# A change to a kernel

A Trainium2 kernel in raw Bass. Each change is traced through the code before it is run; then its result is given, and at the end why.

## The inputs

The reference program's inputs, by name, type and shape:

~~~text
x: float32 [6250, 256]
src: int32 [100000]
dst: int32 [100000]
edge_weight: float32 [100000]
L0_mix_W_qk: float32 [2, 256, 256]
L0_mix_b_qk: float32 [2, 256]
L0_mix_W_v: float32 [256, 256]
L0_mix_b_v: float32 [256]
L0_mix_gamma: float32 [256]
L0_mix_beta: float32 [256]
L0_ffn_gamma: float32 [256]
L0_ffn_beta: float32 [256]
L0_ffn_Wr: float32 [256, 8]
L0_ffn_br: float32 [8]
L0_ffn_W1: float32 [8, 256, 512]
L0_ffn_b1: float32 [8, 512]
L0_ffn_W2: float32 [8, 512, 256]
L0_ffn_b2: float32 [8, 256]
~~~

## The kernel

This version passes the check below. Parts that the changes do not touch are left out, as marked.

~~~python
from contextlib import ExitStack
import concourse.bass as bass
from concourse import mybir
F32 = mybir.dt.float32
BF16 = mybir.dt.bfloat16
I32 = mybir.dt.int32
U32 = mybir.dt.uint32
ALU = mybir.AluOpType
ACT = mybir.ActivationFunctionType
AX_X = mybir.AxisListType.X
P = 128
PI = 3.141592653589793
# ... lines 13 to 16 left out
def gnn_layer(nc, x, src, dst, edge_weight, W_qk, b_qk, W_v, b_v, bn_gamma, bn_beta,
              gamma, beta, Wr, br, W1, b1, W2, b2, out):
    N, D = x.shape
    NE = src.shape[0]
    NX, _, H = W1.shape
    KB = D // P
    NT = (N + P - 1) // P
    FULL = N // P
    TAIL = N - FULL * P
# ... lines 26 to 32 left out
    G = 4
    NOROW = 512.0
    LEVELS = 6
    NEWT = 2 * LEVELS
    FB = 4
    GRP = 4 * P
    STRIDE = N + P + 22
# ... lines 40 to 45 stand in the diff
    ctx = ExitStack()
    with ctx:
        def sb(name, shape, dt=F32):
            return ctx.enter_context(nc.sbuf_tensor(name, shape, dt))
        def sem(name):
            return ctx.enter_context(nc.semaphore(name))
# ... lines 52 to 57 left out
        send_d = dram("send_d", [(NX + 1) * STRIDE, DM])
# ... lines 59 to 82 left out
        x2_all = x_all
        xnT = R2[:, :].rearrange("p (k n) -> p k n", k=KB)
# ... lines 85 to 90 left out
        PT = prep(KB, D)
        lam = prep(KB, D)
        stats = prep(NT, 6)
        w1s = R3[:, 0:NX * KB * H].rearrange("p (e k h) -> p e k h", e=NX, k=KB)
# ... lines 95 to 122 left out
        col0b = chunk(D, dt=BF16)
        soft = Carve(R4)
# ... lines 125 to 137 stand in the diff
        moe = Carve(R2)
        b2B = moe(NX, D)
        w1c = [moe(KB, H) for _ in range(2)]
# ... lines 141 to 147 left out
        ident = sb("ident", [P, P])
        identb = sb("identb", [P, P], BF16)
        tri = sb("tri", [P, P])
        trib = sb("trib", [P, P], BF16)
        ones = sb("ones", [P, P])
        onesb = sb("onesb", [P, P], BF16)
# ... lines 154 to 161 left out
        sought_in = sb("sought_in", [P, G])
# ... lines 163 to 180 stand in the diff
        run_m = sb("run_m", [P, KB])
# ... lines 182 to 192 left out
        poff = sb("poff", [P, 1])
# ... lines 194 to 201 stand in the diff
        topf = sb("topf", [P, 4, 8])
        oh = sb("oh", [P, 2 * 4, NX])
        slotf = sb("slotf", [P, 2 * 4])
        sel = sb("sel", [P, 2 * 4, NX])
        mskb = sb("mskb", [P, 5, NX], BF16)
        slot8 = sb("slot8", [P, 4, NX])
        base8 = sb("base8", [P, NX])
        reg8 = sb("reg8", [P, NX])
        slot_now = [sb(f"slot_now{b}", [P, 2 * 4], U32) for b in range(2)]
        tokens = sb("tokens", [P, 4])
        padf = sb("padf", [P, NX])
        padu = sb("padu", [P, NX], U32)
        topd = sb("topd", [P, NT])
# ... lines 215 to 220 left out
        second = sb("second", [P, 2])
# ... lines 222 to 231 stand in the diff
        for n in ("const consts edges wload xld0 xld1 xld2 xld3 xld4 xld5 xld_tail sines cnt_ready poff_ready counts_own dve act pool pe recs_out ends_in "
# ... lines 233 to 243 stand in the diff
        def chain(eng, s):
            n = [0]
            def link(ins):
                n[0] += 1
                ins.then_inc(s, 1)
                eng.wait_ge(s, n[0])
            link.n = n
            return link
        def at_least(eng, s, v):
            if not isinstance(v, int) or v > 0:
                eng.wait_ge(s, v)
        def settle(eng):
            eng.sem_inc(S["dve_settled"] if eng is nc.vector else S["pool_settled"], 1)
        def bcast_row(ap, n):
            return ap.rearrange("(a n) -> a n", a=1).broadcast_to([P, n])
        sub, v1, v2, v3, lim, isj, sg, twin, dj, tgt, oth, cs, co, csb, cob, single, lastw = [fld[:, i, :] for i in range(17)]
# ... lines 260 to 265 stand in the diff
        NG12 = FULL // 4
        xg_src = x[0:FULL * P, :].rearrange("(t p) d -> p t d", p=P)
        @block.sync
        def _(sp):
            for i, c in enumerate(range(0, FULL, 8)):
                sp.dma_start(x_all[:, c:c + 8, :], xg_src[:, c:c + 8, :]).then_inc(S[f"xld{i}"], 16)
            sp.dma_start(x_all[0:TAIL, FULL, :], x[FULL * P:N, :]).then_inc(S["xld_tail"], 16)
# ... lines 273 to 282 stand in the diff
            sp.dma_start(theta, edge_weight.rearrange("(p l) -> p l", p=EP)).then_inc(S["edges"], 16)
            with nc.allow_non_contiguous_dma(reason="one column of a small vector"):
                sp.dma_start(b1c[:, :, :].rearrange("p e c -> p (e c)"), b1.rearrange("e (c p) -> p (e c)", p=P)).then_inc(S["b1_loaded"], 16)
            sp.wait_ge(S["recs_out"], 1)
            sp.dma_start(incl_out, incl[:, :]).then_inc(S["reserve"], 16)
            with nc.allow_non_contiguous_dma(reason="four words per partition"):
                sp.dma_start(ends_d, incl.rearrange("p (c l) -> p c l", l=BL)[:, :, BL - 1]).then_inc(S["reserve"], 16)
            sp.wait_ge(S["sines"], 2)
            sp.dma_start(rec_d.rearrange("(p l) r -> p (l r)", p=EP), rec.rearrange("p l r -> p (l r)")).then_inc(S["reserve"], 16)
            sp.wait_ge(S["reserve"], 48)
            sp.wait_ge(S["xn_ready"], NG12 + 1)
            sp.dma_start(ends, ends_d.rearrange("a b -> (a b)").rearrange("(o n) -> o n", o=1).broadcast_to([P, NB])).then_inc(S["ends_in"], 16)
            sp.wait_ge(S["bn_ok"], 1)
            sp.wait_ge(S["recs_in"], 2 * 16 * G)
            sp.wait_ge(S["rows_in"], 3 * 16 * G)
            for e in range(NX):
                if e:
                    sp.wait_ge(S["w_loaded"], 32 * e)
                sp.dma_start(w1s[:, e], W1[e].rearrange("(k p) h -> p k h", p=P)).then_inc(S["w_loaded"], 16)
                sp.dma_start(w2s[:, e], W2[e].rearrange("(k p) d -> p k d", p=P)).then_inc(S["w_loaded"], 16)
            sp.wait_ge(S["consts"], 1)
# ... lines 304 to 325 stand in the diff
                r = sp.value_load(ttab[0:1, 1, bass.ds(i, 1)], min_val=0, max_val=(NX + 1) * STRIDE - P)
                sp.dma_start(xm[b], send_d[bass.ds(r, P), :]).then_inc(S[f"xm{b}"], 16)
# ... lines 328 to 330 left out
            with sp.Fori(1, pairs) as k:
                for b in range(2):
                    sp.wait_ge(S["xmT_psum"], k * 2 + (b - 1))
                    sp.wait_ge(S["dest_ready"], k * 2 + (b - 1))
# ... lines 335 to 352 left out
        def _(pool):
# ... lines 354 to 427 left out
            def gather_steps(k):
# ... lines 429 to 437 left out
                for g in range(G):
                    nc.gpsimd.indirect_dma_start(
                        out=recs[:, g, :], out_offset=None, in_=rec_d,
                        in_offset=bass.IndirectOffsetOnAxis(ap=idx[:, 1, g:g + 1], axis=0)).then_inc(S["recs_in"], 16)
# ... lines 442 to 489 left out
            pool.sem_inc(S["B_ready"], 1)
            with pool.Fori(0, n) as k:
# ... lines 492 to 509 stand in the diff
                    out=send_d, out_offset=bass.IndirectOffsetOnAxis(ap=padu[:, e:e + 1], axis=0),
                    in_=zrow[:, :], in_offset=None).then_inc(S["pads"], 16)
            def send_back(i, b, k):
                at_least(pool, S[f"ysc{b}"], k * 16)
                pool.wait_ge(S["dest_ready"], i + 1)
                nc.gpsimd.tensor_copy(dest_now[b][:, :], dest_u[:, bass.ds(i, 1)]).then_inc(S["dest_copied"], 1)
                pool.wait_ge(S["dest_copied"], i + 1)
# ... lines 517 to 521 left out
            pool.wait_ge(S["tiles_ready"], 1)
# ... lines 523 to 529 left out
        def _(act):
# ... lines 531 to 537 stand in the diff
                    last = nc.scalar.activation(junk[:, g, :], ends, ACT.Sign, bias=sought[:, g:g + 1], scale=-1.0,
# ... lines 539 to 553 left out
            def exps(q, W=GRP):
# ... lines 555 to 557 left out
                for kb in range(KB):
                    last = nc.scalar.activation(ex[:, kb, 0:W], bank[2 + kb][:, 0:W], ACT.Exp,
                                                bias=ebias[:, kb:kb + 1], accum_out=gsum[:, kb:kb + 1])
# ... lines 561 to 590 left out
            def better(k, lv):
                into = Yt if lv < LEVELS - 1 else Jt
# ... lines 593 to 623 left out
                better(k, 5)
# ... lines 625 to 666 stand in the diff
                act.wait_ge(S["xmT_psum"], i + 1)
                nc.scalar.activation(xmT[b], bank[b][:, 0:D], ACT.Copy).then_inc(S["xmT_done"], 1)
            def moe_gelu(i, b):
                e = act.value_load(ttab[0:1, 0, bass.ds(i, 1)], min_val=0, max_val=NX - 1)
                at_least(act, S["y_psum"], i)
                for c in range(H // P):
                    if c % 2 == 0:
                        act.wait_ge(S["h_psum"], i * 2 + (c // 2 + 1))
                    last = nc.scalar.activation(hT[b][:, c, :], bank[2 + 2 * b + c // 2][:, (c % 2) * P:(c % 2 + 1) * P], ACT.Gelu,
                                                bias=b1c[:, bass.ds(e, 1), c])
# ... lines 677 to 682 left out
            act.wait_ge(S["tiles_ready"], 1)
# ... lines 684 to 705 left out
        def _(dve):
            link = chain(dve, S["dve"])
            TT, TS, STT = nc.vector.tensor_tensor, nc.vector.tensor_scalar, nc.vector.scalar_tensor_tensor
# ... lines 709 to 719 left out
            link(nc.vector.bn_aggr(mv[0:TAIL, FULL, :], stats[0:TAIL, FULL, :]))
            dve.sem_inc(S["xstats_ok"], 1)
            nc.vector.memset(run_m[:, :], -1e30)
# ... lines 723 to 729 stand in the diff
            def norm_rows(q, b, W=GRP):
                nt, r = (W + P - 1) // P, W % P or P
                at_least(dve, S["mix_psum"], q - 2)
# ... lines 733 to 764 left out
            def weighted_sum(q):
                dve.wait_ge(S["mix_psum"], q + 1)
                for kb in range(KB):
                    last = STT(Pacc[:, kb, :], Pacc[:, kb, :], alpha2[:, kb:kb + 1], bank[6][:, kb * D:(kb + 1) * D],
                               ALU.mult, ALU.add)
# ... lines 770 to 775 stand in the diff
                    weighted_sum(q - 1)
                turned_exps(q, TAIL if const and q == NG12 else GRP)
                if not const or q + 2 <= NG12:
# ... lines 779 to 804 left out
            nc.vector.tensor_copy(n_groups_i[:, :], small[0:1, 1:2]).then_inc(S["ngroups"], 1)
# ... lines 806 to 812 left out
            for kb in range(KB):
                last = TS(Pacc[:, kb, :], Pacc[:, kb, :], rsum[:, kb:kb + 1], None, ALU.mult)
# ... lines 815 to 823 stand in the diff
            link(last)
            for kb in range(KB):
                last = nc.vector.bn_stats(stats[:, kb, :], lam[:, kb, :])
# ... lines 827 to 831 left out
            dve.sem_inc(S["lamstats_ok"], 1)
# ... lines 833 to 838 left out
            for kb in range(KB):
                last = TS(bn[:, kb, :], lam[:, kb, :], bnb_c[:, kb:kb + 1], None, ALU.add)
            link(last)
            dve.sem_inc(S["bn_ok"], 1)
# ... lines 843 to 848 stand in the diff
            n = dve.value_load(n_groups_i[0:1, 0:1], min_val=1, max_val=4 * NE)
# ... lines 850 to 963 left out
                apply_m(n, g)
# ... lines 965 to 1093 stand in the diff
            nc.vector.tensor_copy(padu[:, :], padf[:, :]).then_inc(S["pads_ready"], 1)
            tl(TT(ntile[:, 0, :], base8[:, :], reg8[:, :], ALU.subtract))
# ... lines 1096 to 1113 left out
            dve.sem_inc(S["tiles_ready"], 1)
            dve.wait_ge(S["wexp_done"], 1)
            tl(TS(w_a[:, :], wexp[:, :], 1.0, None, ALU.add))
            tl(nc.vector.reciprocal(w_a[:, :], w_a[:, :]))
# ... lines 1118 to 1123 stand in the diff
                dve.wait_ge(S[f"xm{b}"], uses * 16 + 16)
                TS(second[:, b:b + 1], xm[b][:, D + 1:D + 2], tacc[:, 0, bass.ds(i, 1)], -float(N), ALU.is_equal,
                   ALU.mult).then_inc(S["second_own"], 1)
                dve.wait_ge(S["second_own"], i + 1)
                TT(dest_u[:, bass.ds(i, 1)], second[:, b:b + 1], xm[b][:, D:D + 1], ALU.add).then_inc(S["dest_ready"], 1)
# ... lines 1129 to 1139 left out
            def moe_step(i, b, k, left=3):
                const = isinstance(i, int)
# ... lines 1142 to 1171 left out
        def _(pe):
            link = chain(pe, S["pe"])
            mm, tr = nc.tensor.matmul, nc.tensor.transpose
# ... lines 1175 to 1207 left out
            def mix_step(q, b):
                const = isinstance(q, int)
# ... lines 1210 to 1237 left out
            for db in range(KB):
# ... lines 1239 to 1244 stand in the diff
            n = pe.value_load(n_groups_i[0:1, 0:1], min_val=1, max_val=4 * NE)
# ... lines 1246 to 1251 left out
            def apply_v(k, g):
                pe.wait_ge(S["M_done"], k * G + (g + 1))
# ... lines 1254 to 1340 left out
                apply_m(n, g)
# ... lines 1342 to 1407 stand in the diff
                pe.wait_ge(S[f"xm{b}"], uses * 16 + 16)
                at_least(pe, S["xmT_done"], i - 1)
# ... lines 1410 to 1431 left out
            def moe_step(i, b, k, left=3):
                const = isinstance(i, int)
# ... lines 1434 to 1466 left out
~~~

## The check

Each version is built for the chip and then run in the instruction-level simulator with its race detector on. The run must end, and the outputs must be finite and agree with the reference within bounds. A version can fail by a data race, a semaphore race, a deadlock, NaN or inf, wrong values, a read of memory that it has not written, or a refusal by the build. The simulator fills memory that was never written with NaN and refuses most reads of bytes that still belong to an earlier tile.

## Change 1, to the kernel above

~~~diff
--- before.py
+++ after.py
@@ -40,6 +40,8 @@
     MT = (2 * N + P - 1) // P + NX
     MT += MT % 2
     DM = D + 2
+    DC = D + 2 * NX
+    NXF = 4
     LEAST = ((2 * N + P - 1) // P + 1) // 2
     SPARE = 1
     assert EP * EL == NE and EL % BL == 0 and TAIL and D == 2 * P and H % P == 0
@@ -125,13 +127,14 @@
         xng = [soft(4, D) for _ in range(3)]
         wk, wv, Pacc, wq, wqT, bn = [soft(KB, D) for _ in range(6)]
         bvB = soft(D)
-        addrow = Pacc[:, 0, :]
-        addhi = Pacc[:, 1, 0:P].bitcast(BF16)
+        soft.at = 7184 - KB * D
+        addrow = Pacc.rearrange("p k d -> p (k d)")[:, 0:DC]
+        addhi = Pacc.rearrange("p k d -> p (k d)")[:, DC:DC + DC // 2].bitcast(BF16)
+        turned0 = soft(KB, D)
         late = Carve(R4)
         xt = [late(4, D) for _ in range(2)]
-        stg = [late(KB, GRP) for _ in range(2)]
-        xf = [late(4, DM) for _ in range(2)]
-        xfT = late(KB, GRP)
+        xf = [late(4, DM) for _ in range(NXF)]
+        assert late.at <= 7184 - KB * D
         fin = Carve(R3)
         ya = [fin(4, D) for _ in range(FB)]
         yc = [fin(4, D) for _ in range(FB)]
@@ -163,18 +166,21 @@
         seen = sb("seen", [P, 2, G])
         found = sb("found", [P, 3, G])
         Mrot = sb("Mrot", [P, KB, D])
-        comb = sb("comb", [P, KB, D])
+        comb = sb("comb", [P, KB, DC])
         small = sb("small", [P, 16])
         bq_c = sb("bq_c", [P, KB])
         bk_c = sb("bk_c", [P, KB])
         bng_c = sb("bng_c", [P, KB])
         bnb_c = sb("bnb_c", [P, KB])
-        gamB = sb("gamB", [P, D])
-        betB = sb("betB", [P, D])
+        gam_c = sb("gam_c", [P, KB])
+        bet_c = sb("bet_c", [P, KB])
         wr_s = sb("wr_s", [P, KB, NX])
+        wrg = sb("wrg", [P, KB, NX])
+        add_c = sb("add_c", [P, KB])
+        stdv = sb("stdv", [P, NT])
         brB = sb("brB", [P, NX])
         b1c = sb("b1c", [P, NX, H // P])
-        addparts = sb("addparts", [96, D], BF16)
+        addparts = sb("addparts", [96, DC], BF16)
         mv = sb("mv", [P, NT, 2])
         rstd = sb("rstd", [P, NT])
         nmr = sb("nmr", [P, NT])
@@ -194,8 +200,9 @@
         st2 = sb("st2", [P, 4, 6])
         mv2 = sb("mv2", [P, 4, 2])
         dev = sb("dev", [P, 4])
-        scl = sb("scl", [P, 4])
-        shift = sb("shift", [P, 4])
+        scl = sb("scl", [P, 2, 4])
+        shift = sb("shift", [P, 2, 4])
+        raw = sb("raw", [P, 2, 4, NX])
         lg = sb("lg", [P, 4, NX])
         top = sb("top", [P, 4, 8])
         topi = sb("topi", [P, 4, 8], U32)
@@ -222,10 +229,12 @@
         dest_now = [sb(f"dest_now{b}", [P, 1], U32) for b in range(2)]
         pairs_i = sb("pairs_i", [1, 2], I32)
         ttab = sb("ttab", [1, 2, MT], I32)
-        bank = [ctx.enter_context(nc.psum_tensor(f"bank{i}", [P, 512], F32)) for i in range(8)]
+        twin_banks = [ctx.enter_context(nc.psum_tensor(f"banks{i}", [P, 1024], F32)) for i in range(4)]
+        bank = [twin_banks[i // 2][:, 512 * (i % 2):512 * (i % 2) + 512] for i in range(8)]
+        sums = [twin_banks[i][:, :].rearrange("p (t n) -> p t n", t=2)[:, :, 0:DC] for i in range(3)]
         o1 = [bank[h][:, 0:2 * P].rearrange("p (c n) -> p c n", c=2) for h in range(2)]
         o2 = [bank[2 + h][:, 0:2 * P].rearrange("p (c n) -> p c n", c=2) for h in range(2)]
-        gb = [bank[5 + h][:, :].rearrange("p (c n) -> p c n", c=2) for h in range(2)]
+        gb = [bank[5 + h].rearrange("p (c n) -> p c n", c=2) for h in range(2)]
         TB, apV, misc = bank[4], bank[5], bank[7]
         apM = [bank[6][:, 0:D], bank[5][:, D:2 * D]]
         S = {}
@@ -233,11 +242,11 @@
                   "xn_ready xT_psum xT_done keys_psum ebias_ready exp_done exT_psum exT_done "
                   "mix_psum mix_acc LT_psum o1_psum W_done o2_psum Y_done V_psum V_done M_psum M_done "
                   "blk_seen rows_in pos_seen recs_in sought_next found_own flds_own flds_ready TB_psum marks_ready Lready B_own B_ready GT_psum GT_done Rt_ready ST_ready Y_ready D_psum D_done "
-                  "reserve ngroups comb_pe comb_dve parts_own x2_psum stg_done x2_done "
-                  "std_need std_done scl_ready z_ready xf_ready xfT_psum xfT_done lg_psum msk_ready rank_psum slot_ready "
-                  "w_loaded bias_loaded pads_ready pads zeros_out tiles_ready sc00 sc01 sc02 sc03 sc10 sc11 sc12 sc13 xt0 xt1 xm0 xm1 dest_ready dest_copied "
+                  "reserve ngroups combT_ok comb_pe comb_dve parts_own setup_own wrg_ok x2_psum x2_done "
+                  "std_need std_done scl_ready z_ready msk_ready rank_psum slot_ready b1_psum "
+                  "w_loaded bias_loaded pads_ready pads zeros_out tiles_ready sc0 sc1 sc2 sc3 w1_scaled xt0 xt1 xm0 xm1 dest_ready dest_copied "
                   "xmT_psum xmT_done w1_own b1_loaded h_psum hT_done y_psum y_done ysc0 ysc1 "
-                  "back0 back1 back2 back3 out0 out1 out2 out3 sum_a fin_done wexp_need wexp_done x_own r_own t_own tail_own tokens_next second_own "
+                  "back0 back1 back2 back3 out0 out1 out2 out3 sum_a fin_done wexp_need wexp_done x_own r_own t_own second_own "
                   "scan_ok angles_ok xstats_ok pn_ok pT_ok lamstats_ok bn_ok chunk_init_ok dve_settled pool_settled idx_set empty_group swap_ready swapped").split():
             S[n] = sem("s_" + n)
         block = ctx.enter_context(nc.Block())
@@ -260,6 +269,8 @@
         posA, posB = pos[:, 0, :], pos[:, 1, :]
         c_t, c_o, c_cs, c_co, c_last = [cur[:, i, :] for i in range(5)]
         PERF = 7
+        def sent_by(q, b):
+            return sum(16 * 2 * (4 if j < NG12 else 1) for j in range(q) if j % NXF == b)
         def over_tiles(v, nt):
             return v.rearrange("p (a d) -> p a d", a=1).broadcast_to([v.shape[0], nt, v.shape[1]])
         THIRD = (FULL // 4 - 3) // 9
@@ -273,10 +284,10 @@
             for dstt, s in ((wq, W_qk[0]), (wk, W_qk[1]), (wv, W_v)):
                 sp.dma_start(dstt, s.rearrange("(k p) e -> p k e", p=P)).then_inc(S["wload"], 16)
             sp.dma_start(wr_s[:, :, :], Wr.rearrange("(k p) e -> p k e", p=P)).then_inc(S["wload"], 16)
-            for dstt, s in ((bq_c, b_qk[0]), (bk_c, b_qk[1]), (bng_c, bn_gamma), (bnb_c, bn_beta)):
+            for dstt, s in ((bq_c, b_qk[0]), (bk_c, b_qk[1]), (bng_c, bn_gamma), (bnb_c, bn_beta), (gam_c, gamma), (bet_c, beta)):
                 with nc.allow_non_contiguous_dma(reason="one column of a small vector"):
                     sp.dma_start(dstt[:, :], s.rearrange("(k p) -> p k", p=P)).then_inc(S["wload"], 16)
-            for dstt, s, n in ((bvB, b_v, D), (gamB, gamma, D), (betB, beta, D), (brB, br, NX)):
+            for dstt, s, n in ((bvB, b_v, D), (brB, br, NX)):
                 sp.dma_start(dstt[:, :], bcast_row(s, n)).then_inc(S["wload"], 16)
             sp.dma_start(i_raw, src.rearrange("(p l) -> p l", p=EP)).then_inc(S["edges"], 16)
             sp.dma_start(j_raw, dst.rearrange("(p l) -> p l", p=EP)).then_inc(S["edges"], 16)
@@ -304,22 +315,17 @@
             for t in range(SPARE):
                 r = NX * STRIDE + t * P
                 sp.dma_start(send_d[r:r + P, :], zrow[:, :]).then_inc(S["zeros_out"], 16)
-            def load_x(q, b):
-                sp.dma_start(xt[b], x[bass.ds(q * GRP, GRP), :].rearrange("(t p) d -> p t d", p=P)).then_inc(S[f"xt{b}"], 16)
-            for b in range(2):
-                load_x(b, b)
-            with sp.Fori(1, NG12 // 2) as k:
-                for b in range(2):
-                    sp.wait_ge(S["xf_ready"], k * 2 + (b - 1))
-                    load_x(k * 2 + b, b)
-            sp.wait_ge(S["xf_ready"], NG12 - 1)
+            for q in range(NG12):
+                if q > 1:
+                    sp.wait_ge(S["x2_done"], 2 * (q - 2) + 2)
+                sp.dma_start(xt[q % 2], x[q * GRP:(q + 1) * GRP, :].rearrange("(t p) d -> p t d", p=P)).then_inc(S[f"xt{q % 2}"], 16)
+            sp.wait_ge(S["x2_done"], 2 * (NG12 - 2) + 2)
             sp.dma_start(xt[0][0:TAIL, 0, :], x[FULL * P:N, :]).then_inc(S["xt0"], 16)
-            sp.wait_ge(S["x2_psum"], NG12 + 1)
+            sp.wait_ge(S["x2_psum"], 2 * NG12 + 1)
             sp.dma_start(b2B, b2.rearrange("e h -> (e h)").rearrange("(o n) -> o n", o=1).broadcast_to([P, NX * D]).rearrange("p (e h) -> p e h", e=NX)).then_inc(S["bias_loaded"], 16)
             sp.wait_ge(S["tiles_ready"], 1)
-            for b in range(2):
-                for t in range(4):
-                    sp.wait_ge(S[f"sc{b}{t}"], 32 * (NG12 // 2 + (b == 0 and t == 0)))
+            for b in range(NXF):
+                sp.wait_ge(S[f"sc{b}"], sent_by(NG12 + 1, b))
             sp.wait_ge(S["pads"], 16 * NX)
             sp.wait_ge(S["zeros_out"], 16 * SPARE)
             def load_tile(i, b):
@@ -492,18 +498,18 @@
                 fields(k + 1)
                 gather_steps(k + 2)
                 gather_blocks(k + 3)
-            def scatter(q, b, nt=4, rows_=P):
+            def scatter(q, nt=4, rows_=P):
+                b = q % NXF
+                pool.wait_ge(S["z_ready"], q + 1)
                 pool.wait_ge(S["slot_ready"], q + 1)
-                settle(pool)
                 for t in range(nt):
                     for c in range(2):
                         nc.gpsimd.indirect_dma_start(
-                            out=send_d, out_offset=bass.IndirectOffsetOnAxis(ap=slot_now[b][0:rows_, c * 4 + t:c * 4 + t + 1], axis=0),
-                            in_=xf[b][0:rows_, t, :], in_offset=None).then_inc(S[f"sc{b}{t}"], 16)
-            with pool.Fori(0, NG12 // 2) as k:
-                for b in range(2):
-                    scatter(k * 2 + b, b)
-            scatter(NG12, 0, 1, TAIL)
+                            out=send_d, out_offset=bass.IndirectOffsetOnAxis(ap=slot_now[q % 2][0:rows_, c * 4 + t:c * 4 + t + 1], axis=0),
+                            in_=xf[b][0:rows_, t, :], in_offset=None).then_inc(S[f"sc{b}"], 16)
+            for q in range(NG12):
+                scatter(q)
+            scatter(NG12, 1, TAIL)
             pool.wait_ge(S["pads_ready"], 1)
             for e in range(NX):
                 nc.gpsimd.indirect_dma_start(
@@ -531,7 +537,7 @@
             eps, eps_sq = small[:, 0:1], small[:, 12:13]
             act.wait_ge(S["xstats_ok"], 1)
             act.wait_ge(S["consts"], 1)
-            nc.scalar.activation(rstd[:, :], mv[:, :, 1], ACT.Sqrt, bias=eps).then_inc(S["act"], 1)
+            nc.scalar.activation(stdv[:, :], mv[:, :, 1], ACT.Sqrt, bias=eps).then_inc(S["act"], 1)
             def search(k, gs):
                 at_least(act, S["sought_next"], k)
                 for g in gs:
@@ -625,42 +631,27 @@
             moved_GT(n)
             for g in range(G):
                 apply_v(n, g)
-            def stage(q, b, W=GRP):
-                at_least(act, S["x2_psum"], q - 1)
-                nc.scalar.activation(stg[b][:, :, 0:W], xnT[:, :, bass.ds(q * GRP, W)], ACT.Copy).then_inc(S["stg_done"], 1)
             def norms(q):
                 act.wait_ge(S["std_need"], q + 1)
                 nc.scalar.activation(dev[:, :], mv2[:, :, 1], ACT.Sqrt, bias=eps_sq, scale=1.0 + EPS).then_inc(S["std_done"], 1)
-            def normed(q, b, nt=4, r=P):
+            def normed(q, nt=4, r=P):
                 act.wait_ge(S["scl_ready"], q + 1)
+                if q >= NXF:
+                    act.wait_ge(S[f"sc{q % NXF}"], sent_by(q, q % NXF))
                 for t in range(nt):
-                    last = nc.scalar.activation(xt[b][0:r, t, :], x2_all[0:r, bass.ds(q * 4 + t, 1), :].rearrange("p a d -> p (a d)"),
-                                                ACT.Identity, bias=shift[0:r, t:t + 1], scale=scl[0:r, t:t + 1])
+                    last = nc.scalar.activation(xf[q % NXF][0:r, t, 0:D], x2_all[0:r, q * 4 + t, :], ACT.Identity,
+                                                bias=shift[0:r, q % 2, t:t + 1], scale=scl[0:r, q % 2, t:t + 1])
                 last.then_inc(S["z_ready"], 1)
-            def turned_xf(q, W=GRP):
-                act.wait_ge(S["xfT_psum"], q + 1)
-                for kb in range(KB):
-                    last = nc.scalar.activation(xfT[:, kb, 0:W], bank[2 + kb][:, 0:W], ACT.Copy)
-                last.then_inc(S["xfT_done"], 1)
-            act.wait_ge(S["comb_dve"], 4)
-            stage(0, 0)
-            stage(1, 1)
-            norms(0)
-            normed(0, 0)
-            stage(2, 0)
-            def route_step(q, b):
-                const = isinstance(q, int)
-                turned_xf(q, GRP if not const or q < NG12 else TAIL)
-                if not const or q < NG12:
-                    norms(q + 1)
-                    normed(q + 1, 1 - b, *((1, TAIL) if const and q + 1 == NG12 else (4, P)))
-                if not const or q + 3 <= NG12:
-                    stage(q + 3, 1 - b, TAIL if const and q + 3 == NG12 else GRP)
-            with act.Fori(0, NG12 // 2 - 2) as k:
-                for b in range(2):
-                    route_step(k * 2 + b, b)
-            for q in range(NG12 - 4, NG12 + 1):
-                route_step(q, q % 2)
+            def scale_expert(e):
+                act.wait_ge(S["b1_psum"], e + 1)
+                for kb in range(KB):
+                    last = nc.scalar.activation(w1s[:, e, kb, :], w1s[:, e, kb, :], ACT.Copy, scale=gam_c[:, kb:kb + 1])
+                last.then_inc(S["w1_scaled"], 1)
+            for q in range(NG12 + 1):
+                norms(q)
+                normed(q, *((4, P) if q < NG12 else (1, TAIL)))
+                if 2 <= q < 2 + NX:
+                    scale_expert(q - 2)
             act.wait_ge(S["wexp_need"], 1)
             nc.scalar.activation(wexp[:, :], topd[:, :], ACT.Exp).then_inc(S["wexp_done"], 1)
             def moe_in(i, b):
@@ -723,7 +714,7 @@
             nc.vector.memset(ssum[:, :], 0.0)
             link(nc.vector.memset(Pacc, 0.0))
             dve.wait_ge(S["act"], 1)
-            link(nc.vector.reciprocal(rstd[:, :], rstd[:, :]))
+            link(nc.vector.reciprocal(rstd[:, :], stdv[:, :]))
             link(STT(nmr[:, :], mv[:, :, 0], -1.0, rstd[:, :], ALU.mult, ALU.mult))
             base = link.n[0]
             PERM = 5
@@ -770,6 +761,9 @@
                 last.then_inc(S["mix_acc"], 1)
             dve.wait_ge(S["consts"], 1)
             dve.wait_ge(S["wload"], 16 * 12)
+            for kb in range(KB):
+                last = TS(wrg[:, kb, :], wr_s[:, kb, :], gam_c[:, kb:kb + 1], None, ALU.mult)
+            last.then_inc(S["wrg_ok"], 1)
             def mix_step(q, b):
                 const = isinstance(q, int)
                 if not const or q > 0:
@@ -815,9 +809,9 @@
             link(last)
             dve.sem_inc(S["pn_ok"], 1)
             dve.wait_ge(S["pe"], 2)
-            link(nc.vector.tensor_copy(PT, bank[0][:, :].rearrange("p (a b) -> p a b", a=KB)))
+            link(nc.vector.tensor_copy(PT, bank[0].rearrange("p (a b) -> p a b", a=KB)))
             dve.sem_inc(S["pT_ok"], 1)
-            link(nc.vector.tensor_copy(wqT, bank[1][:, :].rearrange("p (a b) -> p a b", a=KB)))
+            link(nc.vector.tensor_copy(wqT, bank[1].rearrange("p (a b) -> p a b", a=KB)))
             dve.wait_ge(S["pe"], 3)
             for kb in range(KB):
                 last = TT(lam[:, kb, :], bank[2][:, kb * D:(kb + 1) * D], bvB[:, :], ALU.add)
@@ -843,6 +837,27 @@
             for kb in range(KB):
                 last = nc.vector.tensor_copy(Mrot[:, kb, kb * P:(kb + 1) * P], ident[:, :])
             link(last)
+            pl = chain(dve, S["parts_own"])
+            pl(nc.vector.memset(addrow[:, D + NX:DC], 0.0))
+            pl(nc.vector.memset(addparts[:, :], 0.0))
+            dve.wait_ge(S["pe"], 4)
+            pl(nc.vector.tensor_copy(add_c[:, :], bank[3][:, 2 * NX:2 * NX + KB]))
+            for kb in range(KB):
+                last = STT(comb[:, kb, D + NX:DC], bank[3][:, 0:NX], -1.0 / D, wrg[:, kb, :], ALU.mult, ALU.add)
+            pl(last)
+            dve.sem_inc(S["setup_own"], 1)
+            pl(TT(brB[:, :], bank[3][:, NX:2 * NX], brB[:, :], ALU.add))
+            nc.vector.tensor_copy(comb[:, :, 0:D], bank[0].rearrange("p (a b) -> p a b", a=KB))
+            pl(nc.vector.tensor_copy(turned0, bank[1].rearrange("p (a b) -> p a b", a=KB)))
+            pl(nc.vector.tensor_copy(addrow[:, 0:D], bank[2][:, 0:D]))
+            dve.wait_ge(S["pe"], 5)
+            pl(nc.vector.tensor_copy(addrow[:, D:D + NX], bank[2][:, D:D + NX]))
+            for i in range(3):
+                part = addparts[32 * i:32 * i + 1, :]
+                pl(nc.vector.tensor_copy(addhi, addrow))
+                pl(nc.vector.tensor_copy(part, addhi[32 * i:32 * i + 1, :]))
+                if i < 2:
+                    pl(TT(addrow, addrow, addhi, ALU.subtract))
             dve.sem_inc(S["chunk_init_ok"], 1)
             dve.sem_inc(S["M_done"], 1)
             dve.wait_ge(S["empty_group"], 1)
@@ -965,129 +980,99 @@
             dve.wait_ge(S["recs_in"], n * (16 * G) + 2 * 16 * G)
             dve.wait_ge(S["rows_in"], n * (16 * G) + 3 * 16 * G)
             dve.wait_ge(S["Y_ready"], n + 1)
+            dve.wait_ge(S["M_done"], n * G + (G + 1))
+            TT(turned0, turned0, Mrot[:, :, :], ALU.add).then_inc(S["combT_ok"], 1)
             dve.wait_ge(S["comb_pe"], 1)
-            nc.vector.tensor_copy(comb[:, :, :], bank[0][:, :].rearrange("p (a b) -> p a b", a=KB)).then_inc(S["comb_dve"], 1)
-            nc.vector.tensor_copy(addrow, bank[2][:, 0:D]).then_inc(S["comb_dve"], 1)
-            dve.wait_ge(S["comb_dve"], 2)
-            pl = chain(dve, S["parts_own"])
-            pl(nc.vector.memset(addparts[:, :], 0.0))
-            for i in range(3):
-                part = addparts[32 * i:32 * i + 1, :]
-                pl(nc.vector.tensor_copy(addhi, addrow))
-                pl(nc.vector.tensor_copy(part, addhi[32 * i:32 * i + 1, :]))
-                if i < 2:
-                    pl(TT(addrow, addrow, addhi, ALU.subtract))
-            TT(comb[:, :, :], comb[:, :, :], bank[1][:, :].rearrange("p (a b) -> p a b", a=KB), ALU.add)\
-                .then_inc(S["comb_dve"], 1)
+            TT(comb[:, :, 0:D], comb[:, :, 0:D], bank[0].rearrange("p (a b) -> p a b", a=KB), ALU.add).then_inc(S["comb_dve"], 1)
+            dve.wait_ge(S["comb_pe"], 2)
+            nc.vector.tensor_copy(comb[:, :, D:D + NX], bank[3][:, 0:KB * NX].rearrange("p (a e) -> p a e", a=KB)).then_inc(S["comb_dve"], 1)
             nc.vector.memset(mskb[:, :, :], 0.0)
             nc.vector.memset(topd[:, :], 0.0)
             nc.vector.memset(mv2[:, :, :], 1.0)
-            nc.vector.tensor_copy(base8[:, :], reg8[:, :]).then_inc(S["comb_dve"], 1)
-            dve.wait_ge(S["comb_dve"], 4)
-            def own(s, q, per, i):
-                dve.wait_ge(S[s], q * per + i)
-                settle(dve)
-            def sum_rows(q, b, uses, nt=4, r=P):
-                dve.wait_ge(S["x2_psum"], q + 1)
-                dve.wait_ge(S[f"xt{b}"], uses * 16 + 16)
-                for h in range((nt + 1) // 2):
+            xl = chain(dve, S["x_own"])
+            xl(nc.vector.tensor_copy(base8[:, :], reg8[:, :]))
+            def sum_rows(q, nt=4, r=P):
+                b = q % 2
+                halves = range((nt + 1) // 2)
+                dve.wait_ge(S[f"xt{b}"], (q // 2) * 16 + 16)
+                for h in halves:
                     m = min(2, nt - 2 * h)
-                    last = TT(x2_all[0:r, bass.ds(q * 4 + 2 * h, m), :],
-                              bank[h][0:r, 0:m * D].rearrange("p (t d) -> p t d", t=m), xt[b][0:r, 2 * h:2 * h + m, :], ALU.add)
-                last.then_inc(S["x2_done"], 1)
-                dve.wait_ge(S["x2_done"], q + 1)
-                settle(dve)
+                    dve.wait_ge(S["x2_psum"], 2 * q + h + 1)
+                    ps = sums[(2 * q + h) % 3]
+                    TT(raw[0:r, b, 2 * h:2 * h + m, :], ps[0:r, 0:m, D + NX:DC],
+                       stdv[0:r, q * 4 + 2 * h:q * 4 + 2 * h + m].rearrange("p (t a) -> p t a", a=1).broadcast_to([r, m, NX]), ALU.mult)
+                    last = TT(x2_all[0:r, q * 4 + 2 * h:q * 4 + 2 * h + m, :], ps[0:r, 0:m, 0:D], xt[b][0:r, 2 * h:2 * h + m, :], ALU.add)
+                xl(last)
+                for h in halves:
+                    m = min(2, nt - 2 * h)
+                    TT(raw[0:r, b, 2 * h:2 * h + m, :], raw[0:r, b, 2 * h:2 * h + m, :], sums[(2 * q + h) % 3][0:r, 0:m, D:D + NX],
+                       ALU.add).then_inc(S["x2_done"], 1)
                 for t in range(nt):
-                    last = nc.vector.bn_stats(st2[0:r, t, :], x2_all[0:r, bass.ds(q * 4 + t, 1), :].rearrange("p a d -> p (a d)"))
-                last.then_inc(S["x_own"], 1)
-                own("x_own", q, 3, 1)
+                    last = nc.vector.bn_stats(st2[0:r, t, :], x2_all[0:r, q * 4 + t, :])
+                xl(last)
                 for t in range(nt):
                     last = nc.vector.bn_aggr(mv2[0:r, t, :], st2[0:r, t, :])
                 last.then_inc(S["std_need"], 1)
             def norm_scales(q):
                 dve.wait_ge(S["std_done"], q + 1)
-                nc.vector.reciprocal(scl[:, :], dev[:, :]).then_inc(S["x_own"], 1)
-                own("x_own", q, 3, 2)
-                STT(shift[:, :], mv2[:, :, 0], -1.0, scl[:, :], ALU.mult, ALU.mult).then_inc(S["scl_ready"], 1)
-            def norm_gain(q, b, nt=4, r=P):
-                if not isinstance(q, int) or q > 0:
-                    TS(tokens[:, :], tokens[:, :], float(GRP), None, ALU.add).then_inc(S["tokens_next"], 1)
-                dve.wait_ge(S["z_ready"], q + 1)
-                TT(xt[b][0:r, 0:nt, :], xt[b][0:r, 0:nt, :], over_tiles(gamB[0:r, :], nt), ALU.mult).then_inc(S["x_own"], 1)
-            def norm_out(q, b, uses, nt=4, r=P):
-                own("x_own", q, 3, 3)
-                at_least(dve, S["tokens_next"], q)
-                for t in range(nt):
-                    at_least(dve, S[f"sc{b}{t}"], uses * 32)
-                nc.vector.tensor_copy(xf[b][0:r, 0:nt, D], tokens[0:r, 0:nt])
-                TT(xf[b][0:r, 0:nt, 0:D], xt[b][0:r, 0:nt, :], over_tiles(betB[0:r, :], nt), ALU.add).then_inc(S["xf_ready"], 1)
-            def choose(q, b, nt=4, r=P):
-                dve.wait_ge(S["lg_psum"], q + 1)
-                TT(lg[0:r, 0:nt, :], bank[4][0:r, 0:nt * NX].rearrange("p (t e) -> p t e", t=nt), over_tiles(brB[0:r, :], nt),
-                   ALU.add).then_inc(S["r_own"], 1)
-                own("r_own", q, 8, 1)
+                if q > 1:
+                    dve.wait_ge(S["z_ready"], q - 1)
+                xl(nc.vector.reciprocal(scl[:, q % 2, :], dev[:, :]))
+                STT(shift[:, q % 2, :], mv2[:, :, 0], -1.0, scl[:, q % 2, :], ALU.mult, ALU.mult).then_inc(S["scl_ready"], 1)
+            def choose(q, nt=4, r=P):
+                b, v = q % NXF, raw[0:r, q % 2, 0:nt, :]
+                if nt < 4:
+                    xl(nc.vector.memset(mskb[:, :, :], 0.0))
+                xl(TT(lg[0:r, 0:nt, :], v, scl[0:r, q % 2, 0:nt].rearrange("p (t a) -> p t a", a=1).broadcast_to([r, nt, NX]), ALU.mult))
+                xl(TT(lg[0:r, 0:nt, :], lg[0:r, 0:nt, :], over_tiles(brB[0:r, :], nt), ALU.add))
                 for t in range(nt):
                     last = nc.vector.max(top[0:r, t, :], lg[0:r, t, :])
-                last.then_inc(S["r_own"], 1)
-                own("r_own", q, 8, 2)
+                xl(last)
                 for t in range(nt):
                     last = nc.vector.max_index(topi[0:r, t, :], top[0:r, t, :], lg[0:r, t, :])
-                last.then_inc(S["r_own"], 1)
-                own("r_own", q, 8, 3)
-                TT(topd[0:r, bass.ds(q * 4, nt)], top[0:r, 0:nt, 1], top[0:r, 0:nt, 0], ALU.subtract)
-                nc.vector.tensor_copy(topf[0:r, 0:nt, :], topi[0:r, 0:nt, :]).then_inc(S["r_own"], 1)
-                own("r_own", q, 8, 4)
+                xl(last)
+                TT(topd[0:r, q * 4:q * 4 + nt], top[0:r, 0:nt, 1], top[0:r, 0:nt, 0], ALU.subtract)
+                xl(nc.vector.tensor_copy(topf[0:r, 0:nt, :], topi[0:r, 0:nt, :]))
                 for c in range(2):
                     last = TT(oh[0:r, c * 4:c * 4 + nt, :], over_tiles(col0[0:r, 0:NX], nt),
                               topf[0:r, 0:nt, c:c + 1].broadcast_to([r, nt, NX]), ALU.is_equal)
-                last.then_inc(S["r_own"], 1)
-                own("r_own", q, 8, 5)
+                xl(last)
+                TT(mskb[0:r, 0:nt, :], oh[0:r, 0:nt, :], oh[0:r, 4:4 + nt, :], ALU.add).then_inc(S["msk_ready"], 1)
+                if q >= NXF:
+                    dve.wait_ge(S[f"sc{b}"], sent_by(q, b))
+                TS(xf[b][0:r, 0:nt, D], tokens[0:r, 0:nt], float(q * GRP), None, ALU.add)
                 nc.vector.tensor_copy(xf[b][0:r, 0:nt, D + 1], topf[0:r, 0:nt, 0])
-                TT(mskb[0:r, 0:nt, :], oh[0:r, 0:nt, :], oh[0:r, 4:4 + nt, :], ALU.add).then_inc(S["msk_ready"], 1)
-            def place_rows(q, b, nt=4, r=P):
+            def place_rows(q, nt=4, r=P):
                 dve.wait_ge(S["rank_psum"], q + 1)
-                TT(slot8[0:r, 0:nt, :], bank[5][0:r, 0:nt * NX].rearrange("p (t e) -> p t e", t=nt),
-                   over_tiles(base8[0:r, :], nt), ALU.add).then_inc(S["r_own"], 1)
-                own("r_own", q, 8, 6)
-                TT(base8[:, :], bank[5][:, 4 * NX:5 * NX], base8[:, :], ALU.add)
+                xl(TT(slot8[0:r, 0:nt, :], bank[6][0:r, 0:nt * NX].rearrange("p (t e) -> p t e", t=nt),
+                      over_tiles(base8[0:r, :], nt), ALU.add))
+                TT(base8[:, :], bank[6][:, 4 * NX:5 * NX], base8[:, :], ALU.add)
                 for c in range(2):
                     last = TT(sel[0:r, c * 4:c * 4 + nt, :], oh[0:r, c * 4:c * 4 + nt, :], slot8[0:r, 0:nt, :], ALU.mult)
-                last.then_inc(S["r_own"], 1)
-                own("r_own", q, 8, 7)
+                xl(last)
                 for c in range(2):
                     last = nc.vector.tensor_reduce(slotf[0:r, c * 4:c * 4 + nt], sel[0:r, c * 4:c * 4 + nt, :], AX_X, ALU.add)
-                last.then_inc(S["r_own"], 1)
-                own("r_own", q, 8, 8)
+                xl(last)
+                if q > 1:
+                    dve.wait_ge(S[f"sc{(q - 2) % NXF}"], sent_by(q - 1, (q - 2) % NXF))
                 for c in range(2):
-                    last = nc.vector.tensor_copy(slot_now[b][0:r, c * 4:c * 4 + nt], slotf[0:r, c * 4:c * 4 + nt])
+                    last = nc.vector.tensor_copy(slot_now[q % 2][0:r, c * 4:c * 4 + nt], slotf[0:r, c * 4:c * 4 + nt])
                 last.then_inc(S["slot_ready"], 1)
-            def group_step(q, b, uses):
-                n_ = (1, TAIL) if isinstance(q, int) and q + 1 == NG12 else (4, P)
-                m_ = (1, TAIL) if isinstance(q, int) and q == NG12 else (4, P)
-                more = not isinstance(q, int) or q < NG12
-                if more:
-                    sum_rows(q + 1, 1 - b, uses, *n_)
+            def group(q):
+                return (4, P) if q < NG12 else (1, TAIL)
+            sum_rows(0)
+            norm_scales(0)
+            for q in range(NG12 + 1):
+                if q < NG12:
+                    sum_rows(q + 1, *group(q + 1))
+                if q > 0:
+                    place_rows(q - 1, *group(q - 1))
+                if q < NG12:
                     norm_scales(q + 1)
-                if m_[0] < 4:
-                    nc.vector.memset(mskb[:, :, :], 0.0).then_inc(S["tail_own"], 1)
-                    dve.wait_ge(S["tail_own"], 1)
-                choose(q, b, *m_)
-                if more:
-                    norm_gain(q + 1, 1 - b, *n_)
-                place_rows(q, b, *m_)
-                if more:
-                    norm_out(q + 1, 1 - b, uses, *n_)
-            sum_rows(0, 0, 0)
-            norm_scales(0)
-            norm_gain(0, 0)
-            norm_out(0, 0, 0)
-            for q in range(2):
-                group_step(q, q % 2, (q + 1) // 2)
-            with dve.Fori(1, NG12 // 2 - 1) as k:
-                for b in range(2):
-                    group_step(k * 2 + b, b, k + b)
-            for q in range(NG12 - 2, NG12 + 1):
-                group_step(q, q % 2, (q + 1) // 2)
+                choose(q, *group(q))
+            place_rows(NG12, *group(NG12))
+            dve.wait_ge(S["b1_psum"], NX)
+            TT(b1c[:, :, :].rearrange("p e c -> p (e c)"), bank[7][:, 0:NX * (H // P)], b1c[:, :, :].rearrange("p e c -> p (e c)"), ALU.add)
             dve.sem_inc(S["wexp_need"], 1)
             tl = chain(dve, S["t_own"])
             tl(TS(padf[:, :], base8[:, :], prow[:, :], None, ALU.add))
@@ -1118,6 +1103,7 @@
             tl(TT(w_b[:, :], w_a[:, :], wexp[:, :], ALU.mult))
             dve.wait_ge(S["bias_loaded"], 16)
             dve.wait_ge(S["w_loaded"], 16 * 2 * NX)
+            dve.wait_ge(S["w1_scaled"], NX)
             def expert_of(i):
                 return dve.value_load(ttab[0:1, 0, bass.ds(i, 1)], min_val=0, max_val=NX - 1)
             def destinations(i, b, uses):
@@ -1239,6 +1225,33 @@
                 for kb in range(KB):
                     last = mm(bank[2][:, db * D:(db + 1) * D], PT[:, kb, db * P:(db + 1) * P], wv[:, kb, :],
                               start=(kb == 0), stop=(kb == KB - 1))
+            last.then_inc(S["pe"], 1)
+            pe.wait_ge(S["bn_ok"], 1)
+            pe.wait_ge(S["wrg_ok"], 1)
+            for kb in range(KB):
+                mm(bank[3][:, 0:NX], ones[:, :], wrg[:, kb, :], start=(kb == 0), stop=(kb == KB - 1))
+            for kb in range(KB):
+                mm(bank[3][:, NX:2 * NX], bet_c[:, kb:kb + 1].broadcast_to([P, P]), wr_s[:, kb, :], start=(kb == 0), stop=(kb == KB - 1))
+            for rb in range(KB):
+                for kb in range(KB):
+                    mm(bank[3][:, 2 * NX + rb:2 * NX + rb + 1], bn[:, kb, rb * P:(rb + 1) * P], bq_c[:, kb:kb + 1],
+                       start=(kb == 0), stop=(kb == KB - 1))
+            for ib in range(KB):
+                for kb in range(KB):
+                    mm(bank[0][:, ib * D:(ib + 1) * D], wqT[:, kb, ib * P:(ib + 1) * P], bn[:, kb, :],
+                       start=(kb == 0), stop=(kb == KB - 1))
+            for rb in range(KB):
+                for kb in range(KB):
+                    mm(bank[1][:, rb * D:(rb + 1) * D], bn[:, kb, rb * P:(rb + 1) * P], wqT[:, kb, :],
+                       start=(kb == 0), stop=(kb == KB - 1))
+            for kb in range(KB):
+                last = mm(bank[2][:, 0:D], bq_c[:, kb:kb + 1].broadcast_to([P, P]), bn[:, kb, :],
+                          start=(kb == 0), stop=(kb == KB - 1))
+            last.then_inc(S["pe"], 1)
+            pe.wait_ge(S["setup_own"], 1)
+            for a in range(KB):
+                last = mm(bank[2][:, D:D + NX], add_c[:, a:a + 1].broadcast_to([P, P]), comb[:, a, D + NX:DC],
+                          start=(a == 0), stop=(a == KB - 1))
             last.then_inc(S["pe"], 1)
             pe.wait_ge(S["chunk_init_ok"], 1)
             pe.wait_ge(S["empty_group"], 1)
@@ -1342,66 +1355,55 @@
             pe.wait_ge(S["M_done"], n * G + (G + 1))
             for a in range(KB):
                 for b in range(KB):
-                    tr(bank[0][:, b * D + a * P:b * D + (a + 1) * P], Mrot[:, a, b * P:(b + 1) * P], ident[:, :])
+                    last = tr(bank[0][:, b * D + a * P:b * D + (a + 1) * P], Mrot[:, a, b * P:(b + 1) * P], ident[:, :])
+            last.then_inc(S["comb_pe"], 1)
+            pe.wait_ge(S["combT_ok"], 1)
             for ib in range(KB):
-                for kb in range(KB):
-                    mm(bank[1][:, ib * D:(ib + 1) * D], wqT[:, kb, ib * P:(ib + 1) * P], bn[:, kb, :],
-                       start=(kb == 0), stop=(kb == KB - 1))
-            for kb in range(KB):
-                last = mm(bank[2][:, 0:D], bq_c[:, kb:kb + 1].broadcast_to([P, P]), bn[:, kb, :],
-                          start=(kb == 0), stop=(kb == KB - 1))
+                for a in range(KB):
+                    last = mm(bank[3][:, ib * NX:(ib + 1) * NX], turned0[:, a, ib * P:(ib + 1) * P], comb[:, a, D + NX:DC],
+                              start=(a == 0), stop=(a == KB - 1))
             last.then_inc(S["comb_pe"], 1)
-            pe.wait_ge(S["comb_dve"], 4)
-            def sum_pe(q, b, nt=4, r=P, halves=(0, 1)):
-                for h in halves:
-                    if h == 0:
-                        pe.wait_ge(S["stg_done"], q + 1)
-                        at_least(pe, S["x2_done"], q)
-                    m = min(2, nt - 2 * h)
-                    if m <= 0:
-                        continue
-                    mm(bank[h][0:r, 0:m * D].rearrange("p (t d) -> p t d", t=m), onesb[0:96, 0:r], over_tiles(addparts[:, :], m),
-                       start=True, stop=False)
-                    for t in range(2 * h, 2 * h + m):
-                        for kb in range(KB):
-                            last = mm(bank[h][0:r, (t % 2) * D:(t % 2 + 1) * D], stg[b][:, kb, t * P:t * P + r], comb[:, kb, :],
-                                      start=False, stop=(kb == KB - 1 and t == 2 * h + m - 1))
-                    if t == nt - 1:
-                        last.then_inc(S["x2_psum"], 1)
-            def router_pe(q, b, nt=4, r=P):
-                pe.wait_ge(S["xf_ready"], q + 1)
-                for kb in range(KB):
-                    for t in range(nt):
-                        last = tr(bank[2 + kb][:, t * P:t * P + r], xf[b][0:r, t, kb * P:(kb + 1) * P], ident[0:r, 0:r])
-                last.then_inc(S["xfT_psum"], 1)
-                pe.wait_ge(S["xfT_done"], q + 1)
-                for t in range(nt):
+            pe.wait_ge(S["comb_dve"], 2)
+            def sum_pe(q, h, nt=4, r=P):
+                j = 2 * q + h
+                if j > 2:
+                    pe.wait_ge(S["x2_done"], j - 2)
+                for t in range(2 * h, min(2 * h + 2, nt)):
+                    into = sums[j % 3][0:r, t % 2, :]
+                    mm(into, onesb[0:96, 0:r], addparts[:, :], start=True, stop=False)
                     for kb in range(KB):
-                        last = mm(bank[4][0:r, t * NX:(t + 1) * NX], xfT[:, kb, t * P:t * P + r], wr_s[:, kb, :],
-                                  start=(kb == 0), stop=(kb == KB - 1))
-                last.then_inc(S["lg_psum"], 1)
+                        at = q * GRP + t * P
+                        last = mm(into, xnT[:, kb, at:at + r], comb[:, kb, :], start=False, stop=(kb == KB - 1))
+                last.then_inc(S["x2_psum"], 1)
             def rank_pe(q):
                 pe.wait_ge(S["msk_ready"], q + 1)
-                mm(bank[5][:, 0:5 * NX], trib[:, :], mskb[:, :, :].rearrange("p t e -> p (t e)"), start=True, stop=False)
+                mm(bank[6][:, 0:5 * NX], trib[:, :], mskb[:, :, :].rearrange("p t e -> p (t e)"), start=True, stop=False)
                 for t in range(4):
-                    last = mm(bank[5][:, (t + 1) * NX:5 * NX].rearrange("p (t e) -> p t e", e=NX), onesb[:, :],
+                    last = mm(bank[6][:, (t + 1) * NX:5 * NX].rearrange("p (t e) -> p t e", e=NX), onesb[:, :],
                               mskb[:, t:t + 1, :].broadcast_to([P, 4 - t, NX]), start=False, stop=(t == 3))
                 last.then_inc(S["rank_psum"], 1)
+            def bias_through(e):
+                pe.wait_ge(S["w_loaded"], 32 * (e + 1))
+                for c in range(H // P):
+                    for kb in range(KB):
+                        last = mm(bank[7][:, e * (H // P) + c:e * (H // P) + c + 1], w1s[:, e, kb, c * P:(c + 1) * P],
+                                  bet_c[:, kb:kb + 1], start=(kb == 0), stop=(kb == KB - 1))
+                last.then_inc(S["b1_psum"], 1)
             sum_pe(0, 0)
+            sum_pe(0, 1)
+            sum_pe(1, 0)
             sum_pe(1, 1)
-            with pe.Fori(0, NG12 // 2 - 1) as k:
-                for b in range(2):
-                    router_pe(k * 2 + b, b)
-                    sum_pe(k * 2 + (b + 2), b, halves=(0,))
-                    rank_pe(k * 2 + b)
-                    sum_pe(k * 2 + (b + 2), b, halves=(1,))
-            for q in range(NG12 - 2, NG12 + 1):
-                router_pe(q, q % 2, *((4, P) if q < NG12 else (1, TAIL)))
-                if q + 2 == NG12:
-                    sum_pe(NG12, 0, 1, TAIL)
+            for q in range(NG12 + 1):
+                if q + 2 <= NG12:
+                    sum_pe(q + 2, 0, *((4, P) if q + 2 < NG12 else (1, TAIL)))
+                if q < NX:
+                    bias_through(q)
+                if q + 2 < NG12:
+                    sum_pe(q + 2, 1)
                 rank_pe(q)
             pe.wait_ge(S["tiles_ready"], 1)
             pe.wait_ge(S["w_loaded"], 16 * 2 * NX)
+            pe.wait_ge(S["w1_scaled"], NX)
             def expert_of(i):
                 return pe.value_load(ttab[0:1, 0, bass.ds(i, 1)], min_val=0, max_val=NX - 1)
             def turn_x(i, b, uses):
~~~

### Trace

1. Hunks in order.
- Constants: DC = D + 2·NX, NXF = 4.
- R4: addrow/addhi move inside Pacc, turned0 sits at 6672, xf gets four slots, stg and xfT go.
- sb tensors: comb and addparts widen; gam_c, bet_c, wrg, add_c, stdv, raw appear; scl and shift get two slots.
- PSUM: four two-bank tensors, bank views, three `sums`.
- Semaphores: combT_ok, setup_own, wrg_ok, b1_psum, w1_scaled, sc0..sc3 added.
- SP: two more column loads, two fewer row loads, unrolled xt loads, new sc waits.
- Pool: unrolled scatter with a z_ready wait.
- ACT: stdv, norm straight into xf, scaling of w1s.
- DVE: wrg, setup block, new comb finish, sum_rows/choose/place_rows, update of b1c.
- PE: setup products in banks 0 to 3, comb products, sums in banks 0 to 5, rank in bank 6, bias in bank 7.

2. Space. xng takes 3072 words, six tiles of 512 reach 6144, bvB reaches 6400, and turned0 is 6672..7184. Late: 2·1024 + 4·4·258 = 6176, below 6672, so the assert holds. The old late total was also 7184. With NX = 8, DC = 272 and addhi ends at word 408 of Pacc's 512. Removing gamB and betB frees more than the small additions take.

3. wload: 3 + 1 + 6 + 2 = 12 transfers, matching `16 * 12`.

4. Algebra. Bank 3 gives column sums of wrg, and `-1.0 / D` centres them. Then x·wrgc = stdv·(xn·wrgc), because centred columns remove the mean. Comb columns D..D+NX hold comb·wrgc, and addrow's hold add·wrgc. `raw` adds these, scl multiplies, and brB gains beta·Wr. turned0 = bnᵀwqT has rows r, Mrot has the same rows, and PE transposes Mrot for comb. The two forms agree.

5. PSUM sums. `into` is 272 fp32 columns in one bank, below 512. j uses pair j%3. For j = 3, `x2_done >= 1` means j = 0 was consumed; j = 4 needs 2; j = 24 needs 22. DVE increments in its second loop, after all reads of that pair. The pairs cover banks 0..5, rank uses 6 and bias 7, so no two meet.

6. Do the steps deadlock? xld0..xld5 with groups of eight suggest FULL = 48, NG12 = 12. PE starts j = 0, 1, 2, then j = 3 after sum_rows(0). At q = 0 it issues j = 4, bias 0, j = 5 (needs x2_done 3 from sum_rows(1)), then rank 0 after choose(0). DVE q = 1 runs sum_rows(2) on j = 4, 5, then place_rows(0). ACT normed(4) needs scatter 0, whose slots came at DVE q = 1. At q = 12 the tail runs one half. The order advances throughout.

7. scl and shift reuse: norm_scales(q) waits z_ready q−1, which is normed(q−2). dev is read before std_need for the next group. slot_now[q%2] waits on scatter q−2. xf slot q%4 waits `sent_by(q, b)` in both ACT and DVE. sc counts are exact, because scatter(q) cannot begin until after those waits.

8. xt: SP waits 2(q−2)+2, both halves of q−2. xt0 gets 6 + 1 loads, and the tail waits 6·16+16. b2B waits x2_psum 25 = 2·12 + 1, the last reader of xnT.

9. mskb: choose(q) follows place_rows(q−1), which waited rank_psum q, so PE has finished reading. The tail memset has the same cover.

10. w1s: bias_through waits 32(e+1), ACT scales after b1_psum e+1, and DVE and PE wait w1_scaled 8. SP serialises expert loads, so the counts are unambiguous.

11. Setup block. Which bank does PE write after setup_own? DVE does `dve.sem_inc(S["setup_own"], 1)`, then brB from bank 3, comb from bank 0, turned0 from bank 1, then `pl(nc.vector.tensor_copy(addrow[:, 0:D], bank[2][:, 0:D]))`. Only after that does it wait `S["pe"], 5`. PE waits only setup_own, then runs `mm(bank[2][:, D:D + NX], ...)`. Columns 256..263 and columns 0..255 lie in the same 2 KiB bank and the same quadrants. Nothing makes the PE write wait for the DVE read, and nothing makes the read wait for the write. The Trainium skill's PSUM page says any TensorE write and VectorE access to one bank × quadrant must be ordered even at disjoint columns, else PSUM_COLLISION. In a usual timing the two tiny products likely finish while DVE copies banks 0 and 1, but that is no order. The finding stands: an unordered bank conflict.

12. b1c. DVE now does `TT(b1c..., bank[7]..., b1c..., ALU.add)` after waiting only `b1_psum`. The bytes come from SP's DMA, which increments b1_loaded. b1_psum depends on w_loaded, a later DMA on the same queue, and the skill's DMA page says completion is not FIFO per issuing engine. No printed line waits on b1_loaded. Its waits stand in lines left out; if that wait is on ACT after tiles_ready, it does not order this DVE read and write with the DMA. The printed text cannot settle it.

13. DVE to ACT on b1c: the add precedes the tl chain in DVE's in-order queue, and ACT reads after tiles_ready. That direction is ordered.

14. Comb finish: DVE reads bank 0 while PE writes bank 3, which are separate banks. PE's sums wait `comb_dve` 2, after both reads. Mrot has two readers and no writer there.

15. Weighing. The pipeline counts, space and algebra close. Two orderings do not: bank 2 in setup (printed, dependent on whether disjoint columns in one bank are reported) and b1c against its load (dependent on left-out waits). Both are unordered accesses, and bank 2 would be met first. A pass would need the detector to accept bank 2 on timing or bytes. The forecast is a data race.

Verdict before the run: it fails with a data race (chance of passing: 40 in 100).

### Result

The version failed with a data race.

~~~text
PsumBankConflict: PSUM bank conflict (core 0): DVE READ(banks1) and the earlier PE WRITE(banks1) both use PSUM bank 2, partitions 0-31, and nothing orders them: the earlier instruction is PE instruction #380 and engine DVE is only synchronized with PE instructions through #378.
Prior Instruction I-4626 :  PE Matmult out=[dt.float32@banks1_set+256:[[1024, 128], [1, 8]]] in=[dt.float32@comb_set+536:[[544, 128], [1, 8]], dt.float32@add_c_set+1:[[2, 128], [0, 128]]] start_tensor_calc=False stop_tensor_calc=True tile_size=(128, 128) tile_position=(0, 0)  update:S[s_pe]++1
Current Instruction I-2454 : DVE TensorCopy wait:S[s_parts_own]>=6 out=[dt.float32@R4_set+4096:[[7184, 128], [1, 256]]] in=[dt.float32@banks1_set:[[1024, 128], [1, 256]]]  update:S[s_parts_own]++1
  Fil
~~~

## Trying a fix

Step 11 found it: DVE's I-2454, the `addrow[:, 0:D]` copy, against PE's I-4626, #380, writing `banks1` from column 256. `setup_own` must follow that read. Step 12's unguarded `b1c` update likely has the same gap; it gets a wait on `b1_loaded`.

~~~diff
--- before.py
+++ after.py
@@ -846,9 +846,9 @@
                 last = STT(comb[:, kb, D + NX:DC], bank[3][:, 0:NX], -1.0 / D, wrg[:, kb, :], ALU.mult, ALU.add)
             pl(last)
-            dve.sem_inc(S["setup_own"], 1)
             pl(TT(brB[:, :], bank[3][:, NX:2 * NX], brB[:, :], ALU.add))
             nc.vector.tensor_copy(comb[:, :, 0:D], bank[0].rearrange("p (a b) -> p a b", a=KB))
             pl(nc.vector.tensor_copy(turned0, bank[1].rearrange("p (a b) -> p a b", a=KB)))
             pl(nc.vector.tensor_copy(addrow[:, 0:D], bank[2][:, 0:D]))
+            dve.sem_inc(S["setup_own"], 1)
             dve.wait_ge(S["pe"], 5)
             pl(nc.vector.tensor_copy(addrow[:, D:D + NX], bank[2][:, D:D + NX]))
@@ -1072,4 +1072,5 @@
                 choose(q, *group(q))
             place_rows(NG12, *group(NG12))
+            dve.wait_ge(S["b1_loaded"], 16)
             dve.wait_ge(S["b1_psum"], NX)
             TT(b1c[:, :, :].rearrange("p e c -> p (e c)"), bank[7][:, 0:NX * (H // P)], b1c[:, :, :].rearrange("p e c -> p (e c)"), ALU.add)
~~~

`pl` waits for the `addrow` copy before `setup_own` rises, so PE's write to bank 2 comes after the read. The copy needs only `pe` at 4, raised before PE waits, so no cycle forms. The `b1_loaded` wait needs one load of 16, issued early. The later sums, scatters and scaling had not been shown clean by this run, and a hidden fault there is the main risk; the counts traced close. Chance of passing: 70 in 100.

The patched version passed the check.

The patched version passed, in the simulator and not on a chip, so the bank 2 conflict is gone. The patch cures it with the order that was missing and keeps the rest of the change. It gives up letting the small product run beside the DVE copies that now precede `setup_own`. The `b1_loaded` wait rests on left-out lines and was not tested alone, so the need for it is not proven.

## Why change 1 failed

The deciding rule, in the Trainium skill's PSUM page, goes by bank × 32-partition quadrant, not by address, so disjoint columns give no protection.

Before the change, PE raised `comb_pe` after its last product in the bank, DVE copied `addrow` only after that, and PE went on only at `comb_dve` 4.

A chip would be harmed if the two overlapped in time: the page gives `PSUM_COLLISION`, status 1004, and wrong read data.

The trace in hindsight. The forecast of a data race was right, and step 11 decided it. Its remark on the usual timing fits the message, which names the PE write as the earlier of the two and says that nothing orders them. The doubt in step 15, whether disjoint columns are reported, is settled: they are.

Step 12 rested on left-out lines, so the sentence "Both are unordered accesses" in step 15 says more of `b1c` than the printed code shows. The patched version adds `dve.wait_ge(S["b1_loaded"], 16)` before the `b1c` update; whether the check would have reported anything there without that wait was not run.

To carry over. When a change adds a matmul into spare columns of a PSUM bank, check that every other engine's access to the same bank and 32-partition quadrants is ordered with it by a semaphore: either the increment releasing the matmul comes after that access has completed, not merely after its operands are ready, or the access waits for the matmul.
